# A change to a kernel

A Trainium2 kernel in raw Bass. Each change is traced through the code before it is run; then its result is given, and at the end why.

## The inputs

From the reference program:

~~~python
kernel_name = 'mk_audio_tower_d1_tok_aud1d256_r4_f6013a'
~~~

The reference program's inputs, by name, type and shape:

~~~text
x: float32 [16, 4000]
L0_attn_Wq: float32 [64, 512]
L0_attn_Wk: float32 [64, 512]
L0_attn_Wv: float32 [64, 512]
L0_attn_Wo: float32 [512, 64]
L0_ffn_sW1: float32 [64, 64]
L0_ffn_sb1: float32 [64]
L0_ffn_sW2: float32 [64, 128]
L0_ffn_sb2: float32 [128]
L0_ffn_sW3: float32 [128, 64]
L0_ffn_sb3: float32 [64]
L0_ffn_eW1: float32 [4, 64, 128]
L0_ffn_eb1: float32 [4, 128]
L0_ffn_eW2: float32 [4, 128, 64]
L0_ffn_eb2: float32 [4, 64]
L0_ffn_eW3: float32 [4, 64, 64]
L0_ffn_eb3: float32 [4, 64]
L0_ffn_gW: float32 [64, 4]
L0_ffn_gb: float32 [4]
~~~

## The kernel

This version passes the check below. Parts that the changes do not touch are left out, as marked.

~~~python
from contextlib import ExitStack
import numpy as np
import concourse.bass as bass
from concourse import mybir
ALU = mybir.AluOpType
ACT = mybir.ActivationFunctionType
F32 = mybir.dt.float32
F16 = mybir.dt.float16
I32 = mybir.dt.int32
AX_X = mybir.AxisListType.X
NB, NS = 16, 4000
UP, WIN = 4, 64
HOP = WIN // UP
NW = (UP * (NS - 1) + 1 - WIN) // WIN + 1
P = (NW + 1) // 2
TAP = 2 * HOP + 3
TAPS, TAPS0 = 36, 64
NBIN = WIN // 2 + 1
F, H, E = WIN, 8, 4
R = F // 2
NG = NB // 2
TB = 2 * P
TG = 2 * TB
QSCALE = 64.0
SCORE_SCALE = float(F) ** 0.5 / QSCALE
ALPHA, BETA = 0.12, 0.9
PARTS = ((0, 0, 2), (1, 0, 3), (0, 1, 4), (1, 1, 5), (2, None, 6), (3, None, 6))
EPS = 1e-5
STAGE = 512
OUT_BANK, LAST_BANK = 6, (7, 3)
def columns(sizes):
    at, out = 0, {}
    for name, n in sizes:
        out[name] = (at, at + n)
        at += n
    return out, at
CF, NCF = columns([("interp", 128), ("dft", 128), ("fold4", 128), ("minus_low", 1)])
CH, NCH = columns([("ident", 128), ("spread", 4 * 128)])
WA, NWA = columns([("q", H * F), ("k", H * F), ("v", H * F), ("o", H * F)])
WF, NWF = columns([("w1", E * 128 + F), ("gate", E), ("w2", E * F), ("w2s", 128), ("w3", 3 * F),
                   ("b1", E + 1), ("b2", 3), ("gb", E), ("b3", 2 * F)])
NV = 4 * E + 2
KV = 72
TAP_COLS = (slice(0, 4 * P), slice(4 * P, 8 * P), slice(8 * P, NB * P))
# ... lines 45 to 81 left out
def build(nc, x, cf_in, ch_in, wa_in, wf_in, out, y_dram):
    with ExitStack() as ctx:
        def sb(name, shape, dt=F32):
            return ctx.enter_context(nc.sbuf_tensor(name, shape, dt))
        def sem(name):
            return ctx.enter_context(nc.semaphore(name))
# ... lines 88 to 115 left out
        XT = sb("XT", [128, 3, TG], F16)
        YP = sb("YP", [128, 2, 2, 2, TG], F16)
        YS = sb("YS", [128, 3, H, TG], F16)
        probs = sb("probs", [P, 3, 4, TB])
        ZS = sb("ZS", [128, 2, 2, TG])
        h2 = sb("h2", [P, NB * 2, F])
        ln = sb("ln", [P, 4, F])
        lnsq = sb("lnsq", [P, 4, F])
        lnst = sb("lnst", [P, 6, 4])
        x2 = sb("x2", [P, 4, F])
        x2s = sb("x2s", [P, 2, 4, 2 * F], F16)
        X2T = sb("X2T", [128, NG, TG], F16)
        w1h = sb("w1h", [128, E * 128 + F + E], F16)
        w1l = sb("w1l", [128, E * 128 + F + E], F16)
        wg = sb("wg", [128, 2, E], F16)
        b3h = sb("b3h", [KV, 2 * F], F16)
        b3s = sb("b3s", [KV, 2 * F], F16)
        gt = sb("gt", [P, 5, NB, E])
        gs = sb("gs", [P, 8, NB])
        w16 = sb("w16", [P, NB, KV], F16)
        WT = sb("WT", [KV, NB, P], F16)
        H2r = sb("H2r", [128, 2, 2, TG])
        res = sb("res", [P, 2, 2, 2, F])
        ps = ctx.enter_context(nc.psum_tensor("ps", [128, 8, 512], F32))
        def half_bank(n, rows, tiles):
            return ps[0:rows, n, :].bitcast(F16)[:, 0:tiles * 128].rearrange("p (t n) -> p t n", t=tiles)
        ident16 = ch[:, slice(*CH["ident"])]
# ... lines 143 to 157 left out
        y_out = [[sem(f"y_out{i}_{k}") for k in range(2)] for i in range(2)]
        y_in = [[sem(f"y_in{i}_{k}") for k in range(2)] for i in range(3)]
        yd_mm, yd_hi, yd_lo = (sem(s) for s in ("yd_mm", "yd_hi", "yd_lo"))
        s_mm, s_act, z_mm, z_cp = (sem(s) for s in ("s_mm", "s_act", "z_mm", "z_cp"))
        ao_mm, h2_done = (sem(s) for s in ("ao_mm", "h2_done"))
        mirrored, packed = sem("mirrored"), sem("packed")
        ln_dve, ln_pool, x2s_done, x2t_mm, x2t_cp = (sem(s) for s in ("ln_dve", "ln_pool", "x2s_done", "x2t_mm", "x2t_cp"))
        w1_split, gate_mm, gate_dve, gate_act, b3_hi = (
            sem(s) for s in ("w1_split", "gate_mm", "gate_dve", "gate_act", "b3_hi"))
        route_done, wt_mm, wt_cp = (sem(s) for s in ("route_done", "wt_mm", "wt_cp"))
        l1_mm, l1_act, l1_dve, l2_mm, l2_act = (sem(s) for s in ("l1_mm", "l1_act", "l1_dve", "l2_mm", "l2_act"))
        wb_mm, mix_done, l3_mm, res_done = (
            sem(s) for s in ("wb_mm", "mix_done", "l3_mm", "res_done"))
# ... lines 171 to 174 left out
        def columns_of(b):
            return slice(0, TG) if b is None else slice(b * TB, (b + 1) * TB)
        unit_of = [(bb, half) for half in range(2) for bb in range(2)]
        def spread_bank(g, k):
            return 2 if (g, k) == (NG - 1, 1) else 5
        def shared_banks(g):
            return (0, 1) if g == NG - 1 else (3, 4)
        def y_bank(g, k):
            return 7 if g == 1 or (g, k) == (2, 1) else 6
        def stage_read(eng, g, k):
            eng.wait_ge(y_in[g % 3][k], sum(32 if n < 3 else 64 for n in range(g % 3, g + 1, 3) if n))
        @block.sync
        def _(sp):
            for i, cols in enumerate(TAP_COLS):
                if i == 1:
                    sp.wait_ge(pad_set, 2)
# ... lines 191 to 198 left out
            def send(g, k):
                if g < 3:
                    for hl, ready in enumerate((y_hi, y_lo)):
                        sp.wait_ge(ready, 2 * g + k - 1)
                        sp.dma_start(y_dram[g - 1][hl, k], YP[:, g % 2, hl, k, :]).then_inc(y_part_out[g - 1][k][hl], 16)
                    return
                sp.wait_ge(y_lo, 2 * g + k - 1)
                sp.dma_start(y_dram[g - 1][:, k, :, 0:TG].rearrange("h p n -> p h n"),
                             YP[:, g % 2, :, k, :]).then_inc(y_out[g % 2][k], 16)
# ... lines 208 to 247 left out
        def _(pe):
            mm = nc.tensor.matmul
            def keep_warm(count):
                for _ in range(count):
                    mm(ps[:, 0, :].rearrange("p (a n) -> p a n", a=4), warm[:],
                       warm[:].unsqueeze(1).broadcast_to([128, 4, 128]), start=True, stop=True)
# ... lines 254 to 301 left out
            def x_transpose(g):
# ... lines 303 to 307 left out
                if g >= 1:
                    pe.wait_ge(xt_cp, g)
                if g in (2, 3):
                    pe.wait_ge(y_lo, 2 * g - 2)
                if g >= 4:
                    pe.wait_ge(h2_done, g - 3)
                if g >= 5:
                    pe.wait_ge(x2t_cp, g - 4)
                xt = half_bank(7 if g else 1, 128, 4)
                for i in range(4):
                    for c in range(4):
                        f0 = R // 2 * (c % 2)
                        t = nc.tensor.transpose(xt[R * c:R * c + R, i, 0:P],
                                                xs[:, 4 * g + i, f0:f0 + R // 2, :].rearrange("p f r -> p (f r)"),
                                                ident16[0:P, 0:P])
                t.then_inc(xt_mm, 1)
            def y_project(g, k):
# ... lines 325 to 334 left out
                for i in range(4):
                    last = mm(ps[R * i:R * i + R, y_bank(g, k), 0:TG], scoreP[:, k, 8 * i:8 * i + 8, :].rearrange("p f m -> p (f m)"), XT[:, g % 3, :],
                              start=True, stop=True)
                last.then_inc(y_mm, 1)
            def y_part(i):
                p, b, bank = PARTS[i]
                cols = columns_of(b)
                if i == 0:
                    pe.wait_ge(xt_cp, 1)
                    pe.wait_ge(wprod_lo, 1)
                    pe.wait_ge(wout_cp, 1)
                if i == 5:
                    pe.wait_ge(yd_lo, 5)
                slot = 4 * (p % 2) + 2 * (p // 2)
                mm(ps[:, bank, cols], scoreW[:, slot:slot + 2].rearrange("p h f r -> p (h f r)"), XT[:, 0, cols],
                   start=True, stop=True).then_inc(yd_mm, 1)
            def scores(n):
# ... lines 352 to 357 left out
                if g == 0:
                    key = (2 * bb + cj) * P
                    for i in range(2):
                        pair = 2 * half + i
                        pe.wait_ge(yd_lo, (5 if half else 3 if bb else 1) + i)
                        for hl in range(2):
                            for j in range(2):
                                last = mm(ps[0:P, 2 * (n % 2) + j, i * TB:(i + 1) * TB],
                                          XT[F * j:F * j + F, 0, key:key + P],
                                          YS[F * j:F * j + F, 0, 2 * pair + hl, bb * TB:(bb + 1) * TB],
                                          start=(hl == 0), stop=(hl == 1))
                    last.then_inc(s_mm, 1)
                    return
                for j in range(2):
                    for c in range(4):
                        k0, k1 = R * c, min(R * c + R, P)
                        last = mm(ps[k0:k1, 2 * (n % 2) + j, 0:TG].rearrange("p (h n) -> p h n", h=2),
                                  XT[:, g % 3, (2 * bb + cj) * P + k0:(2 * bb + cj) * P + k1],
                                  YS[:, g % 3, 4 * half + 2 * j:4 * half + 2 * j + 2, bb * TB:(bb + 1) * TB],
                                  start=True, stop=True)
                last.then_inc(s_mm, 1)
            def mix(n):
                g, t = divmod(n, 8)
                u, cj = t // 2, t % 2
                bb, half = unit_of[u]
                keys = P - cj
                pe.wait_ge(s_act, n + 1)
                if cj == 0 and 4 * g + u >= 2:
                    pe.wait_ge(z_cp, 4 * g + u - 1)
                if n in (0, 2):
                    pe.wait_ge(yd_lo, 3 + n // 2)
                for hh in range(4):
                    last = mm(ps[R * hh:R * hh + R, 4 + bb, half * TB:(half + 1) * TB],
                              xn[0:keys, 4 * g + 2 * bb + cj, :], probs[0:keys, n % 3, hh, :],
                              start=(cj == 0), stop=(cj == 1))
                last.then_inc(z_mm, 1)
            def attn_out(g):
                pe.wait_ge(z_cp, 4 * g + 4)
                for t in range(4):
                    for half in range(2):
                        for c in range(4):
                            q0, q1 = R * c, min(R * c + R, P)
                            last = mm(ps[q0:q1, 7, t * F:(t + 1) * F], ZS[:, g % 2, half, t * P + q0:t * P + q1],
                                      outW[:, half, :], start=(half == 0), stop=(half == 1))
                last.then_inc(ao_mm, 1)
            def x2_transpose(g):
                pe.wait_ge(x2s_done, g + 1)
                pe.wait_ge(h2_done, min(g + 2, NG))
                if g == NG - 1:
                    pe.wait_ge(x2t_cp, g)
                xt = half_bank(7, 128, 4)
                for i in range(4):
                    for c in range(4):
                        last = nc.tensor.transpose(xt[R * c:R * c + R, i, 0:P], x2s[:, g % 2, i, R * c:R * c + R],
                                                   ident16[0:P, 0:P])
                last.then_inc(x2t_mm, 1)
            def gates(r):
                bank = 6 + r
                if r == 0:
                    pe.wait_ge(w1_split, 5)
                    pe.wait_ge(y_lo, 2 * NG - 2)
                pe.wait_ge(x2t_cp, 4 * r + 4)
                for i in range(NB):
                    row = NB * r + i
                    last = mm(ps[0:P, bank, 2 * i * E:2 * (i + 1) * E],
                              X2T[:, row // 4, (row % 4) * P:(row % 4 + 1) * P],
                              wg[:].rearrange("p k e -> p (k e)"), start=True, stop=True)
                last.then_inc(gate_mm, 1)
            def routing_T(r):
                pe.wait_ge(route_done, r + 1)
                pe.wait_ge(w16_set, 1)
                wt = half_bank(6 + r, KV, 8)
                for b in range(8):
                    last = nc.tensor.transpose(wt[:, b, 0:P], w16[:, 8 * r + b, :], ident16[0:P, 0:P])
                last.then_inc(wt_mm, 1)
            x_transpose(0)
            for i in range(4):
                y_part(i)
            x_transpose(1)
            for n in range(8 * NG):
# ... lines 438 to 455 left out
                if t == (5 if g == 1 else 4) and 1 <= g < NG - 2:
                    y_project(g + 2, 1)
                if t == (6 if g == 1 else 3) and g >= 1:
                    if g + 2 < NG:
                        pe.wait_ge(xt_cp, g + 3)
                    else:
                        pe.wait_ge(x2t_cp, g - 2)
                    attn_out(g - 1)
                if t == 7 and g >= 2:
                    x2_transpose(g - 2)
                if n == 8 * (NG - 2) + 1:
                    gates(0)
            for n in (8 * NG - 2, 8 * NG - 1):
                mix(n)
            def layer1(g, e):
                n = (E + 1) * g + e
                if n >= 3:
                    pg, pu = divmod(n - 3, E + 1)
                    if pu < 3:
                        pe.wait_ge(l1_act, 3 * pg + pu + 1)
                    else:
                        pe.wait_ge(l1_dve, 2 * pg + pu - 2)
                for k, w in enumerate((w1h, w1l)):
                    for c in range(2):
                        if e < E:
                            last = mm(ps[F * c:F * c + F, n % 3, 0:TG], w[:, e * 128 + F * c:e * 128 + F * c + F],
                                      X2T[:, g, :], start=(k == 0), stop=(k == 1))
                        else:
                            last = mm(ps[F * c:F * c + F, n % 3, 0:TB].rearrange("p (b n) -> p b n", b=2),
                                      w[:, E * 128:E * 128 + F],
                                      X2T[:, g, :].rearrange("p (b c n) -> p b c n", b=2, c=2)[:, :, c, :],
                                      start=(k == 0), stop=(k == 1))
                last.then_inc(l1_mm, 1)
            def layer2(g, k):
                if g >= 1 and k == 0:
                    pe.wait_ge(l2_act, 3 * g)
                if k < 2:
                    pe.wait_ge(l1_act, 3 * g + (2, 3)[k])
                    if k == 1:
                        pe.wait_ge(l1_dve, 2 * g + 1)
                    for j in range(2):
                        e = 2 * k + j
                        last = mm(ps[F * j:F * j + F, 3 + k, 0:TG],
                                  wf[:, WF["w2"][0] + e * F:WF["w2"][0] + (e + 1) * F], H1[:, g % 2, e, :],
                                  start=True, stop=True)
                else:
                    if g < NG - 1:
                        pe.wait_ge(l2_act, 3 * g + 2)
                    pe.wait_ge(l1_dve, 2 * g + 2)
                    for m in range(2):
                        for c in range(2):
                            at = WF["w2s"][0] + F * m
                            last = mm(ps[F * m:F * m + F, shared_banks(g)[c], 0:TB], wf[F * c:F * c + F, at:at + F],
                                      H1[F * c:F * c + F, g % 2, E, 0:TB], start=True, stop=True)
                last.then_inc(l2_mm, 1)
            def spread(g, k):
                m = 2 * g + k
# ... lines 513 to 518 left out
                for c in range(2):
                    for e in range(2):
                        at = CH["spread"][0] + (2 * k + c) * 128 + F * e
                        o = ps[F * e:F * e + F, spread_bank(g, k), 0:TG].rearrange("p (b c n) -> p b c n", b=2, c=2)[:, :, c, :]
                        last = mm(o, ch[0:KV, at:at + F], WT[:, 2 * g:2 * g + 2, :], start=True, stop=True)
                last.then_inc(wb_mm, 1)
            def layer3(g):
                pe.wait_ge(mix_done, 2 * g + 2)
# ... lines 527 to 529 left out
                for t in range(4):
# ... lines 531 to 541 left out
                    if t == 3 or (g == NG - 1 and t == 1):
                        last.then_inc(l3_mm, 1)
            pe.wait_ge(w1_split, 5)
            pe.wait_ge(s_act, 8 * NG)
            for e in range(3):
                layer1(0, e)
            pe.wait_ge(x2t_cp, NG - 2)
            attn_out(NG - 1)
            for e in range(3, E + 1):
                layer1(0, e)
            routing_T(0)
            for g in range(NG + 1):
                if g < NG:
# ... lines 555 to 587 left out
        def parts(rows):
            return xs[:, rows, :, 0], xs[:, rows, :, 1], xn[:, rows, :]
# ... lines 590 to 592 left out
            def __init__(self, eng, s):
                self.eng, self.s, self.n = eng, s, 0
            def done(self, ins):
                ins.then_inc(self.s, 1)
                self.n += 1
                return self.n
            def wait(self, n=None):
                self.eng.wait_ge(self.s, self.n if n is None else n)
        @block.vector
        def _(dve):
# ... lines 603 to 615 left out
            def wide(row, rows, n, of):
                return of[:, row, rows].unsqueeze(2).broadcast_to([P, rows.stop - rows.start, n])
            def peaks(rows):
                return mag[:, rows, NBIN:NBIN + 1].broadcast_to([P, rows.stop - rows.start, NBIN])
            def power(rows, q):
                dve.wait_ge(sq_done, q)
                dve1_at["power", rows.start] = st.done(
                    v.tensor_tensor(spec2[:, rows, 1:NBIN - 1], spec2[:, rows, 1:NBIN - 1],
                                    spec2[:, rows, NBIN:F], ALU.add))
            def over(rows):
                dve1_at["over", rows.start] = st.done(
                    v.scalar_tensor_tensor(masked[:, rows, :], peaks(rows), -ALPHA, mag[:, rows, 0:NBIN],
                                           ALU.mult, ALU.add))
            def distance(rows):
                st.wait(st.done(v.tensor_tensor(masked[:, rows, :], masked[:, rows, :], mag[:, rows, 0:NBIN], ALU.mult)))
                dve1_at["dist", rows.start] = st.done(
                    v.scalar_tensor_tensor(dist[:, rows, :], peaks(rows), -BETA, masked[:, rows, :],
                                           ALU.mult, ALU.add))
# ... lines 634 to 650 left out
            def soft_minimum(rows):
                st.wait()
                dve1_at["token", rows.start] = st.done(
                    v.tensor_tensor(tok[:, rows, 0:NBIN], masked[:, rows, :], dist[:, rows, :], ALU.subtract))
            def total(rows, of, plus=0.0):
                st.wait()
                if plus:
                    st.done(v.scalar_tensor_tensor(norm[:, 1, rows], of[:, rows, 0], -plus, of[:, rows, R],
                                                   ALU.add, ALU.add))
                else:
                    st.done(v.tensor_tensor(norm[:, 1, rows], of[:, rows, 0], of[:, rows, R], ALU.add))
                st.wait(st.done(v.tensor_reduce(norm[:, 0, rows], of[:, rows, 0:NBIN], AX_X, ALU.add)))
                st.done(v.scalar_tensor_tensor(norm[:, 2, rows], norm[:, 0, rows], 2.0, norm[:, 1, rows],
                                               ALU.mult, ALU.subtract))
            def centre(rows):
                st.wait()
                dve1_at["centred", rows.start] = st.done(
                    v.scalar_tensor_tensor(mag[:, rows, 0:NBIN], wide(2, rows, NBIN, norm), -1.0 / F,
                                           tok[:, rows, 0:NBIN], ALU.mult, ALU.add))
            def square(rows):
                st.wait()
                st.done(v.tensor_tensor(masked[:, rows, :], mag[:, rows, 0:NBIN], mag[:, rows, 0:NBIN], ALU.mult))
            def variance(rows):
                st.wait()
                dve1_at["variance", rows.start] = st.done(
                    v.tensor_scalar(norm[:, 3, rows], norm[:, 2, rows], 1.0 / F, EPS, ALU.mult, ALU.add))
# ... lines 677 to 696 left out
            def x_take(g):
                dve.wait_ge(xt_mm, g + 1)
                if g >= 3:
                    dve.wait_ge(s_mm, 8 * (g - 2))
                v.tensor_copy(XT[:, g % 3, :].rearrange("p (t n) -> p t n", t=4),
                              half_bank(7 if g else 1, 128, 4)[:, :, 0:P]).then_inc(xt_cp, 1)
            def y_cast(g, k):
                m = 2 * g + k - 2
                dve.wait_ge(y_mm, m + 1)
                if g in (3, 4):
                    dve.wait_ge(y_part_out[g - 3][k][0], 16)
                if g >= 5:
                    dve.wait_ge(y_out[g % 2][k], 16 * ((g - 3) // 2))
                v.tensor_copy(YP[:, g % 2, 0, k, :], ps[:, y_bank(g, k), 0:TG]).then_inc(y_hi, 1)
            def y_rest(g, k):
                m = 2 * g + k - 2
                dve.wait_ge(y_hi, m + 1)
                if g in (3, 4):
                    dve.wait_ge(y_part_out[g - 3][k][1], 16)
                v.tensor_tensor(YP[:, g % 2, 1, k, :], ps[:, y_bank(g, k), 0:TG], YP[:, g % 2, 0, k, :],
                                ALU.subtract).then_inc(y_lo, 1)
            def y_take(g, k):
                y_cast(g, k)
                y_rest(g, k)
            def z_take(g, u):
                bb, half = unit_of[u]
                dve.wait_ge(z_mm, 8 * g + 2 * u + 2)
                if g >= 2:
                    dve.wait_ge(ao_mm, g - 1)
                v.tensor_copy(ZS[:, g % 2, half, bb * TB:(bb + 1) * TB],
                              ps[:, 4 + bb, half * TB:(half + 1) * TB]).then_inc(z_cp, 1)
            def add_attention(g):
                rows = slice(4 * g, 4 * g + 4)
                dve.wait_ge(ao_mm, g + 1)
                dve.wait_ge(mirrored, 2)
                v.scalar_tensor_tensor(h2[:, rows, :], ps[0:P, 7, 0:4 * F].rearrange("p (t f) -> p t f", f=F), 0.0,
                                       tok[:, rows, :], ALU.max, ALU.add).then_inc(h2_done, 1)
            def centre2(g):
                rows = slice(4 * g, 4 * g + 4)
                dve.wait_ge(h2_done, g + 1)
                v.tensor_reduce(lnst[:, 0, :], h2[:, rows, :], AX_X, ALU.add).then_inc(ln_dve, 1)
                dve.wait_ge(ln_dve, 3 * g + 1)
                if g >= 1:
                    dve.wait_ge(x2s_done, g)
                v.scalar_tensor_tensor(ln[:], lnst[:, 0, :].unsqueeze(2).broadcast_to([P, 4, F]), -1.0 / F,
                                       h2[:, rows, :], ALU.mult, ALU.add).then_inc(ln_dve, 1)
            def squares2(g):
                dve.wait_ge(ln_pool, 5 * g + 1)
                v.tensor_reduce(lnst[:, 2, :], lnsq[:], AX_X, ALU.add).then_inc(ln_dve, 1)
            def x2_take(g):
                dve.wait_ge(x2t_mm, g + 1)
                v.tensor_copy(X2T[:, g, :].rearrange("p (t n) -> p t n", t=4),
                              half_bank(7, 128, 4)[:, :, 0:P]).then_inc(x2t_cp, 1)
            gst = Steps(dve, gate_dve)
            def step(ins):
                gst.wait(gst.done(ins))
            def per_token(row):
                return gs[:, row].unsqueeze(2).broadcast_to([P, NB, E])
            def gate_logits(r):
                if r:
                    dve.wait_ge(wt_mm, r)
                dve.wait_ge(gate_mm, r + 1)
                gb = wf[0:P, slice(*WF["gb"])].unsqueeze(1).broadcast_to([P, NB, E])
                step(v.tensor_reduce(gt[:, 0], ps[0:P, 6 + r, 0:2 * NB * E].rearrange("p (t k e) -> p t e k", k=2, e=E),
                                     AX_X, ALU.add))
                step(v.tensor_tensor(gt[:, 0], gt[:, 0], gb, ALU.add))
                step(v.tensor_reduce(gs[:, 0], gt[:, 0], AX_X, ALU.max))
                gst.done(v.tensor_tensor(gt[:, 0], gt[:, 0], per_token(0), ALU.subtract))
                gate_at["logits", r] = gst.n
            def gate_softmax(r):
                dve.wait_ge(gate_act, 4 * r + 2)
                step(v.reciprocal(gt[:, 2], gt[:, 2]))
                step(v.tensor_tensor(gt[:, 1], gt[:, 1], gt[:, 2], ALU.mult))
                gst.done(v.tensor_reduce(gs[:, 1], gt[:, 1], AX_X, ALU.add))
            def gate_scale(r):
                gst.wait()
                step(v.reciprocal(gs[:, 2], gs[:, 1]))
                gst.done(v.tensor_tensor(gt[:, 1], gt[:, 1], per_token(2), ALU.mult))
            def count_wins(d):
                gst.wait()
                gst.done(v.tensor_tensor(gt[:, 0, :, 0:E - d], gt[:, 0, :, 0:E - d], gt[:, 1 + d, :, 0:E - d], ALU.add))
                gst.wait()
                gst.done(v.tensor_tensor(gt[:, 0, :, d:E], gt[:, 0, :, d:E], gt[:, 1 + d, :, 0:E - d], ALU.subtract))
            def gate_wins_near(r):
                gst.wait()
                for e in range(E):
                    gst.done(v.memset(gt[:, 0, :, e], float(e)))
                for d in range(1, E):
                    gst.done(v.tensor_tensor(gt[:, 1 + d, :, 0:E - d], gt[:, 1, :, 0:E - d], gt[:, 1, :, d:E], ALU.is_ge))
                count_wins(1)
            def gate_wins_far(r):
                for d in range(2, E):
                    count_wins(d)
            def gate_gap(r):
                gst.wait()
                gst.done(v.tensor_scalar(gt[:, 2], gt[:, 0], float(E - 1), None, ALU.is_equal))
                step(v.tensor_scalar(gt[:, 3], gt[:, 0], float(E - 2), None, ALU.is_equal))
                step(v.tensor_tensor(gt[:, 4], gt[:, 2], gt[:, 3], ALU.subtract))
                step(v.tensor_tensor(gt[:, 4], gt[:, 4], gt[:, 1], ALU.mult))
                gst.done(v.tensor_reduce(gs[:, 4], gt[:, 4], AX_X, ALU.add))
                gate_at["gap", r] = gst.n
            def gate_rows(r):
                dve.wait_ge(gate_act, 4 * r + 4)
                gst.done(v.tensor_tensor(gt[:, 2], gt[:, 2], per_token(5), ALU.mult))
                step(v.tensor_tensor(gt[:, 3], gt[:, 3], per_token(6), ALU.mult))
                step(v.tensor_tensor(gt[:, 0], gt[:, 2], gt[:, 3], ALU.add))
                wv = w16[:, 8 * r:8 * r + 8, 0:2 * NV].rearrange("p b (c v) -> p b c v", c=2)
                weight = gt[:, 0].rearrange("p (b c) e -> p b c e", c=2)
                for k in (0, 2 * E):
                    gst.done(v.tensor_copy(wv[:, :, :, k:k + E], weight))
                step(v.memset(wv[:, :, :, 4 * E:NV], 1.0))
                gst.done(v.tensor_tensor(wv[:, :, :, E:2 * E], weight, wv[:, :, :, 0:E], ALU.subtract))
                v.tensor_tensor(wv[:, :, :, 3 * E:4 * E], weight, wv[:, :, :, 0:E], ALU.subtract).then_inc(route_done, 1)
            def routing_take(r):
                dve.wait_ge(wt_mm, r + 1)
                v.tensor_copy(WT[:, 8 * r:8 * r + 8, :], half_bank(6 + r, KV, 8)[:, :, 0:P]).then_inc(wt_cp, 1)
            def part_low(i):
                p, b, bank = PARTS[i]
                cols = columns_of(b)
                dve.wait_ge(yd_hi, i + 1)
                v.tensor_tensor(YS[:, 0, 2 * p + 1, cols], ps[:, bank, cols], YS[:, 0, 2 * p, cols],
                                ALU.subtract).then_inc(yd_lo, 1)
# ... lines 819 to 855 left out
            for g in range(2, NG):
# ... lines 857 to 875 left out
                if g == NG - 1:
                    gate_gap(0)
                if g == NG - 2:
                    gate_softmax(0)
                    gate_scale(0)
                z_take(g, 2)
                x2_take(g - 2)
                squares2(g - 1)
            z_take(NG - 1, 3)
            gate_rows(0)
            def relu1(g, e):
                n = (E + 1) * g + e
                dve.wait_ge(l1_mm, n + 1)
                if g >= 2:
                    dve.wait_ge(l2_mm, 3 * (g - 1))
                wide1 = TG if e < E else TB
                v.tensor_scalar(H1[:, g % 2, e, 0:wide1], ps[:, n % 3, 0:wide1],
                                wf[:, WF["b1"][0] + e:WF["b1"][0] + e + 1],
                                0.0, ALU.add, ALU.max).then_inc(l1_dve, 1)
            def weigh(g, k):
                dve.wait_ge(l2_act, 3 * g + k + 1)
                dve.wait_ge(wb_mm, 2 * g + k + 1)
                if g >= 2:
                    dve.wait_ge(l3_mm, g - 1)
                v.tensor_tensor(H2[:, g % 2, k, :], H2r[:, g % 2, k, :], ps[:, spread_bank(g, k), 0:TG], ALU.mult).then_inc(mix_done, 1)
            def finish_last(b):
                dve.wait_ge(l3_mm, NG + b)
                if b == 0:
                    dve.wait_ge(out_done[1], 32 * (NG // 2 - 1))
                rows = slice(2 * NB - 4 + 2 * b, 2 * NB - 2 + 2 * b)
                v.tensor_tensor(res[:, 1, b], ps[0:P, LAST_BANK[b], 2 * b * F:2 * (b + 1) * F].rearrange("p (t f) -> p t f", f=F),
                                h2[:, rows, :], ALU.add).then_inc(res_done, 1)
            def finish(g):
                dve.wait_ge(l3_mm, g + 1)
                if g >= 2:
                    dve.wait_ge(out_done[g % 2], 32 * (g // 2))
                v.tensor_tensor(res[:, g % 2].rearrange("p b c f -> p (b c) f"),
                                ps[0:P, OUT_BANK, 0:4 * F].rearrange("p (t f) -> p t f", f=F),
                                h2[:, 4 * g:4 * g + 4, :], ALU.add).then_inc(res_done, 1)
# ... lines 915 to 956 left out
        def _(act):
# ... lines 958 to 967 left out
            def spectrum_square(q):
                act.wait_ge(dft_mm, q + 1)
                fn(spec2[:, 8 * q:8 * q + 8, :], ps[0:P, q, :].rearrange("p (t f) -> p t f", f=F),
                   ACT.Square).then_inc(sq_done, 1)
# ... lines 972 to 976 left out
            spectrum_square(3)
            act.wait_ge(dve1, dve1_at["peak"])
            fn(mag[:, first, :], spec2[:, first, 0:NBIN + 1], ACT.Sqrt).then_inc(act1, 1)
            act.wait_ge(dve1, dve1_at["power", rest.start])
            fn(mag[:, others, 0:NBIN], spec2[:, others, 0:NBIN], ACT.Sqrt).then_inc(act1, 1)
            def mask(rows):
                act.wait_ge(dve1, dve1_at["over", rows.start])
                fn(masked[:, rows, :], masked[:, rows, :], ACT.Sigmoid).then_inc(act1, 1)
            def distance_plus(rows):
                act.wait_ge(dve1, dve1_at["dist", rows.start])
                fn(dist[:, rows, :], dist[:, rows, :], ACT.Exp).then_inc(idle_set, 1)
                act.wait_ge(idle_set, {0: 2, 8: 3}[rows.start])
                fn(dist[:, rows, :], dist[:, rows, :], ACT.Ln, bias=1.0).then_inc(act1, 1)
            mask(first)
            act.wait_ge(wfold_mm, 1)
            fn(wkT[:].rearrange("p a n -> p (a n)"), ps[:, 5, 0:H // 2 * R], ACT.Copy).then_inc(wk_cp, 1)
            mask(others)
            distance_plus(first)
            distance_plus(others)
            act.wait_ge(vfold_mm, 1)
            fn(wvT[:].rearrange("p h n -> p (h n)"), ps[0:F, 3, 0:H * R], ACT.Copy).then_inc(wv_cp, 1)
            act.wait_ge(wprod_mm, 1)
            fn(scoreW[:].rearrange("p (i s) f r -> p i (s f r)", i=2), ps[:, 6:8, 0:4 * F],
               ACT.Copy, scale=QSCALE).then_inc(wprod_hi, 1)
            fn(idle[:, 2:3], idle[:, 0:1], ACT.Sigmoid)
            act.wait_ge(wout_mm, 1)
            fn(outW[:].rearrange("p a f -> p (a f)"), ps[:, 2, 0:2 * F], ACT.Copy).then_inc(wout_cp, 1)
            def part_high(i):
                p, b, bank = PARTS[i]
                cols = columns_of(b)
                act.wait_ge(yd_mm, i + 1)
                fn(YS[:, 0, 2 * p, cols], ps[:, bank, cols], ACT.Copy).then_inc(yd_hi, 1)
            for i in range(4):
                part_high(i)
            def gate_sigmoids(r):
                act.wait_ge(gate_dve, gate_at["logits", r])
                fn(gt[:, 1], gt[:, 0], ACT.Sigmoid).then_inc(gate_act, 1)
                fn(gt[:, 2], gt[:, 0], ACT.Sigmoid, scale=-1.0).then_inc(gate_act, 1)
            def gap_sigmoids(r):
                act.wait_ge(gate_dve, gate_at["gap", r])
                fn(gs[:, 5], gs[:, 4], ACT.Sigmoid).then_inc(gate_act, 1)
                fn(gs[:, 6], gs[:, 4], ACT.Sigmoid, scale=-1.0).then_inc(gate_act, 1)
            for n in range(8 * NG):
                act.wait_ge(s_mm, n + 1)
                if n >= 3:
                    act.wait_ge(z_mm, n - 2)
                fn(probs[:, n % 3].rearrange("p (j h) n -> p j (h n)", j=2), ps[0:P, 2 * (n % 2):2 * (n % 2) + 2, 0:TG],
                   ACT.Sigmoid, scale=SCORE_SCALE).then_inc(s_act, 1)
                if n in (0, 2):
                    part_high(4 + n // 2)
                if n in (6, 7):
                    hl = n - 6
                    act.wait_ge((y_hi, y_lo)[hl], 3)
                    act.dma_start(y_dram[1][hl, 0], YP[:, 0, hl, 0, :]).then_inc(y_part_out[1][0][hl], 16)
                if n == 8 * (NG - 2) + 4:
                    gate_sigmoids(0)
                if n == 8 * (NG - 1) + 7:
                    gap_sigmoids(0)
            def relu1(g, e):
                n = (E + 1) * g + e
                act.wait_ge(l1_mm, n + 1)
                if g >= 2:
                    act.wait_ge(l2_mm, 3 * (g - 1))
                fn(H1[:, g % 2, e, :], ps[:, n % 3, 0:TG], ACT.Relu,
                   bias=wf[:, WF["b1"][0] + e:WF["b1"][0] + e + 1]).then_inc(l1_act, 1)
            def relu2(g, k):
                n = 3 * g + k
                act.wait_ge(l2_mm, n + 1)
                if g >= 2:
                    act.wait_ge(l3_mm, g - 1)
                if k < 2:
                    dst, src = H2r[:, g % 2, k, :], ps[:, 3 + k, 0:TG]
# ... lines 1049 to 1056 left out
            for g in range(NG):
                for k in range(3):
# ... lines 1059 to 1063 left out
                    if g == 3 and k == 1:
                        gap_sigmoids(1)
            act.wait_ge(res_done, NG + 1)
            act.dma_start(out[NB - 2:NB, NW - 1, :].rearrange("(a b) f -> a b f", a=1),
                          res[P - 1:P, 1, :, 0, :]).then_inc(out_done[1], 16)
        @block.gpsimd
        def _(pool):
            v = nc.gpsimd
            v.memset(warm[:], 0.0).then_inc(warm_set, 1)
            v.memset(tapsT[:, 8 * P:NB * P], 0.0).then_inc(pad_pool, 1)
            v.memset(half_neg[:], -0.5).then_inc(half_set, 1)
            v.memset(idle[:], 0.0).then_inc(idle_set, 1)
            v.memset(w16[:, :, 2 * NV:KV], 0.0).then_inc(w16_set, 1)
            pool.wait_ge(half_set, 1)
            def inverse_deviation(rows, of):
                pool.wait_ge(dve1, dve1_at["variance", of.start])
                v.tensor_tensor(norm[:, 4, rows], norm[:, 3, rows], half_neg[0:P, rows],
                                ALU.pow).then_inc(rstd_done, 1)
            def split_rows(g):
                rows = slice(4 * g, 4 * g + 4)
                pool.wait_ge(rstd_done, min(g + 2, 7))
                v.tensor_tensor(xn[:, rows, :], mag[:, rows, 0:R],
                                norm[:, 4, rows].unsqueeze(2).broadcast_to([P, 4, R]), ALU.mult).then_inc(xn_pool, 1)
                high, low, full = parts(rows)
                pool.wait_ge(xn_pool, 2 * g - 1)
                v.tensor_copy(high, full).then_inc(xn_pool, 1)
                pool.wait_ge(xn_pool, 2 * g)
                v.tensor_tensor(low, full, high, ALU.subtract).then_inc(xs_pool, 1)
            def norm2(g):
                pool.wait_ge(ln_dve, 3 * g + 2)
                v.tensor_tensor(lnsq[:], ln[:], ln[:], ALU.mult).then_inc(ln_pool, 1)
                pool.wait_ge(ln_dve, 3 * g + 3)
                v.tensor_scalar(lnst[:, 3, :], lnst[:, 2, :], 1.0 / F, EPS, ALU.mult, ALU.add).then_inc(ln_pool, 1)
                pool.wait_ge(ln_pool, 5 * g + 2)
                v.tensor_tensor(lnst[:, 4, :], lnst[:, 3, :], half_neg[0:P, 0:4], ALU.pow).then_inc(ln_pool, 1)
                pool.wait_ge(ln_pool, 5 * g + 3)
                v.tensor_tensor(x2[:], ln[:], lnst[:, 4, :].unsqueeze(2).broadcast_to([P, 4, F]),
                                ALU.mult).then_inc(ln_pool, 1)
                pool.wait_ge(ln_pool, 5 * g + 4)
                if g >= 2:
                    pool.wait_ge(x2t_mm, g - 1)
                v.tensor_copy(x2s[:, g % 2, :, 0:F], x2[:]).then_inc(ln_pool, 1)
                pool.wait_ge(ln_pool, 5 * g + 5)
                v.tensor_tensor(x2s[:, g % 2, :, F:2 * F], x2[:], x2s[:, g % 2, :, 0:F],
                                ALU.subtract).then_inc(x2s_done, 1)
            pool.wait_ge(dve1, dve1_at["squares", first.start])
            for g in range(2):
                rows = slice(4 * g, 4 * g + 4)
                v.tensor_tensor(norm[:, 4, rows], norm[:, 2, rows], half_neg[0:P, rows], ALU.pow).then_inc(rstd_done, 1)
            pool.wait_ge(rstd_done, 2)
            v.tensor_scalar(norm[:, 4, 4:8], norm[:, 4, 4:8], float(F) ** 0.5, None, ALU.mult).then_inc(rstd_done, 1)
            split_rows(1)
            pool.wait_ge(wprod_lo, 1)
            for k in range(2):
                v.tensor_copy(scoreP[:, k].rearrange("p f (j i) -> p i j f", i=2),
                              scoreW[:, :, :, 0].rearrange("p (i a j) f -> p i a j f", i=2, a=2)[:, :, k]).then_inc(packed, 1)
            pool.wait_ge(act1, 6)
            v.tensor_tensor(tok[:, later, 0:NBIN], masked[:, later, :], dist[:, later, :],
                            ALU.subtract).then_inc(token_pool, 1)
            def square_rows(rows):
                v.tensor_tensor(masked[:, rows, :], mag[:, rows, 0:NBIN], mag[:, rows, 0:NBIN],
                                ALU.mult).then_inc(square_pool, 1)
            pool.wait_ge(dve1, dve1_at["total", third.start])
            v.tensor_scalar(norm[:, 5, third], norm[:, 2, third], 1.0 / F, None, ALU.mult).then_inc(centre_pool, 1)
            pool.wait_ge(centre_pool, 1)
            v.tensor_tensor(mag[:, third, 0:NBIN], tok[:, third, 0:NBIN],
                            norm[:, 5, third].unsqueeze(2).broadcast_to([P, third.stop - third.start, NBIN]),
                            ALU.subtract).then_inc(centre_pool, 1)
            pool.wait_ge(centre_pool, 2)
            square_rows(third)
            inverse_deviation(slice(8, 12), third)
            split_rows(2)
            inverse_deviation(slice(12, 16), third)
            split_rows(3)
            pool.wait_ge(dve1, dve1_at["centred", later.start])
            square_rows(later)
            pool.wait_ge(token_pool, 1)
            for rows in (slice(0, 16), later):
                v.tensor_copy(tok[:, rows, NBIN:F], tok[:, rows, NBIN - 2:0:-1]).then_inc(mirrored, 1)
            inverse_deviation(slice(16, 20), later)
            split_rows(4)
            pool.wait_ge(ffn_w_in, 16)
            v.tensor_copy(w1h[:], wf[:, 0:E * 128 + F + E]).then_inc(w1_split, 1)
            pool.wait_ge(w1_split, 1)
            v.tensor_tensor(w1l[:], wf[:, 0:E * 128 + F + E], w1h[:], ALU.subtract).then_inc(w1_split, 1)
            b3 = wf[0:KV, slice(*WF["b3"])]
            v.tensor_copy(b3h[:], b3).then_inc(b3_hi, 1)
            pool.wait_ge(b3_hi, 1)
            v.tensor_scalar(b3h[:], b3h[:], cf[0:KV, slice(*CF["minus_low"])], None, ALU.mult).then_inc(b3_hi, 1)
            pool.wait_ge(b3_hi, 2)
# ... lines 1154 to 1164 left out
def stacked(*blocks):
    return np.concatenate([a for a, n in blocks for _ in range(n)], axis=0)
def kernel(**inputs):
# ... lines 1168 to 1176 left out
    def put(name, at, rows, block):
        c0 = WF[name][0] + at
        wf[rows:rows + block.shape[0], c0:c0 + block.shape[1]] = block
# ... lines 1180 to 1207 left out
    aps = [nc.dram_tensor(n, v.shape, mybir.dt.from_np(v.dtype), kind="ExternalInput").ap() for n, v in arrays.items()]
    out = nc.dram_tensor("tower_out", (NB, NW, F), F32, kind="ExternalOutput").ap()
    y_stage = [nc.dram_tensor(f"y_stage{g}", (2, 2, 128, TG if g < 3 else STAGE), F16, kind="Internal").ap()
# ... lines 1211 to 1215 left out
~~~

## The check

Each version is built for the chip and then run in the instruction-level simulator with its race detector on. The run must end, and the outputs must be finite and agree with the reference within bounds. A version can fail by a data race, a semaphore race, a deadlock, NaN or inf, wrong values, a read of memory that it has not written, or a refusal by the build. The simulator fills memory that was never written with NaN and refuses most reads of bytes that still belong to an earlier tile.

## Change 1, to the kernel above

~~~diff
--- before.py
+++ after.py
@@ -26,6 +26,7 @@
 ALPHA, BETA = 0.12, 0.9
 PARTS = ((0, 0, 2), (1, 0, 3), (0, 1, 4), (1, 1, 5), (2, None, 6), (3, None, 6))
 EPS = 1e-5
+NX = NG - 2
 STAGE = 512
 OUT_BANK, LAST_BANK = 6, (7, 3)
 def columns(sizes):
@@ -123,8 +124,8 @@
         lnsq = sb("lnsq", [P, 4, F])
         lnst = sb("lnst", [P, 6, 4])
         x2 = sb("x2", [P, 4, F])
-        x2s = sb("x2s", [P, 2, 4, 2 * F], F16)
-        X2T = sb("X2T", [128, NG, TG], F16)
+        x2s = sb("x2s", [128, 2, 4, 2 * F], F16)
+        X2T = sb("X2T", [128, NG, 4, 128], F16)
         w1h = sb("w1h", [128, E * 128 + F + E], F16)
         w1l = sb("w1l", [128, E * 128 + F + E], F16)
         wg = sb("wg", [128, 2, E], F16)
@@ -161,7 +162,8 @@
         s_mm, s_act, z_mm, z_cp = (sem(s) for s in ("s_mm", "s_act", "z_mm", "z_cp"))
         ao_mm, h2_done = (sem(s) for s in ("ao_mm", "h2_done"))
         mirrored, packed = sem("mirrored"), sem("packed")
-        ln_dve, ln_pool, x2s_done, x2t_mm, x2t_cp = (sem(s) for s in ("ln_dve", "ln_pool", "x2s_done", "x2t_mm", "x2t_cp"))
+        ln_dve, ln_pool, x2s_done, x2t_mm, x2t_cp, x2t_in, x2s_pad = (
+            sem(s) for s in ("ln_dve", "ln_pool", "x2s_done", "x2t_mm", "x2t_cp", "x2t_in", "x2s_pad"))
         w1_split, gate_mm, gate_dve, gate_act, b3_hi = (
             sem(s) for s in ("w1_split", "gate_mm", "gate_dve", "gate_act", "b3_hi"))
         route_done, wt_mm, wt_cp = (sem(s) for s in ("route_done", "wt_mm", "wt_cp"))
@@ -181,6 +183,13 @@
             return (0, 1) if g == NG - 1 else (3, 4)
         def y_bank(g, k):
             return 7 if g == 1 or (g, k) == (2, 1) else 6
+        def x2_ready(eng, g):
+            if g < NX:
+                eng.wait_ge(x2t_in, 16 * (g + 1))
+            else:
+                eng.wait_ge(x2t_cp, g - NX + 1)
+        def x2_cols(g):
+            return X2T[:, g, :, 0:P]
         def stage_read(eng, g, k):
             eng.wait_ge(y_in[g % 3][k], sum(32 if n < 3 else 64 for n in range(g % 3, g + 1, 3) if n))
         @block.sync
@@ -311,8 +320,6 @@
                     pe.wait_ge(y_lo, 2 * g - 2)
                 if g >= 4:
                     pe.wait_ge(h2_done, g - 3)
-                if g >= 5:
-                    pe.wait_ge(x2t_cp, g - 4)
                 xt = half_bank(7 if g else 1, 128, 4)
                 for i in range(4):
                     for c in range(4):
@@ -404,11 +411,11 @@
                 pe.wait_ge(x2s_done, g + 1)
                 pe.wait_ge(h2_done, min(g + 2, NG))
                 if g == NG - 1:
-                    pe.wait_ge(x2t_cp, g)
+                    pe.wait_ge(x2t_cp, 1)
                 xt = half_bank(7, 128, 4)
                 for i in range(4):
                     for c in range(4):
-                        last = nc.tensor.transpose(xt[R * c:R * c + R, i, 0:P], x2s[:, g % 2, i, R * c:R * c + R],
+                        last = nc.tensor.transpose(xt[R * c:R * c + R, i, 0:P], x2s[0:P, g % 2, i, R * c:R * c + R],
                                                    ident16[0:P, 0:P])
                 last.then_inc(x2t_mm, 1)
             def gates(r):
@@ -416,11 +423,13 @@
                 if r == 0:
                     pe.wait_ge(w1_split, 5)
                     pe.wait_ge(y_lo, 2 * NG - 2)
-                pe.wait_ge(x2t_cp, 4 * r + 4)
+                x2_ready(pe, NX - 1 if r else 3)
+                if r:
+                    x2_ready(pe, NG - 1)
                 for i in range(NB):
                     row = NB * r + i
                     last = mm(ps[0:P, bank, 2 * i * E:2 * (i + 1) * E],
-                              X2T[:, row // 4, (row % 4) * P:(row % 4 + 1) * P],
+                              X2T[:, row // 4, row % 4, 0:P],
                               wg[:].rearrange("p k e -> p (k e)"), start=True, stop=True)
                 last.then_inc(gate_mm, 1)
             def routing_T(r):
@@ -459,16 +468,16 @@
                     if g + 2 < NG:
                         pe.wait_ge(xt_cp, g + 3)
                     else:
-                        pe.wait_ge(x2t_cp, g - 2)
+                        pe.wait_ge(h2_done, g - 1)
                     attn_out(g - 1)
-                if t == 7 and g >= 2:
-                    x2_transpose(g - 2)
-                if n == 8 * (NG - 2) + 1:
+                if n == 8 * (NG - 2) + 3:
                     gates(0)
             for n in (8 * NG - 2, 8 * NG - 1):
                 mix(n)
             def layer1(g, e):
                 n = (E + 1) * g + e
+                if e == 0:
+                    x2_ready(pe, g)
                 if n >= 3:
                     pg, pu = divmod(n - 3, E + 1)
                     if pu < 3:
@@ -478,12 +487,12 @@
                 for k, w in enumerate((w1h, w1l)):
                     for c in range(2):
                         if e < E:
-                            last = mm(ps[F * c:F * c + F, n % 3, 0:TG], w[:, e * 128 + F * c:e * 128 + F * c + F],
-                                      X2T[:, g, :], start=(k == 0), stop=(k == 1))
+                            last = mm(ps[F * c:F * c + F, n % 3, 0:TG].rearrange("p (t n) -> p t n", t=4), w[:, e * 128 + F * c:e * 128 + F * c + F],
+                                      x2_cols(g), start=(k == 0), stop=(k == 1))
                         else:
                             last = mm(ps[F * c:F * c + F, n % 3, 0:TB].rearrange("p (b n) -> p b n", b=2),
                                       w[:, E * 128:E * 128 + F],
-                                      X2T[:, g, :].rearrange("p (b c n) -> p b c n", b=2, c=2)[:, :, c, :],
+                                      X2T[:, g].rearrange("p (b c) n -> p b c n", c=2)[:, :, c, 0:P],
                                       start=(k == 0), stop=(k == 1))
                 last.then_inc(l1_mm, 1)
             def layer2(g, k):
@@ -545,7 +554,7 @@
             pe.wait_ge(s_act, 8 * NG)
             for e in range(3):
                 layer1(0, e)
-            pe.wait_ge(x2t_cp, NG - 2)
+            pe.wait_ge(h2_done, NG - 1)
             attn_out(NG - 1)
             for e in range(3, E + 1):
                 layer1(0, e)
@@ -744,9 +753,8 @@
                 dve.wait_ge(ln_pool, 5 * g + 1)
                 v.tensor_reduce(lnst[:, 2, :], lnsq[:], AX_X, ALU.add).then_inc(ln_dve, 1)
             def x2_take(g):
-                dve.wait_ge(x2t_mm, g + 1)
-                v.tensor_copy(X2T[:, g, :].rearrange("p (t n) -> p t n", t=4),
-                              half_bank(7, 128, 4)[:, :, 0:P]).then_inc(x2t_cp, 1)
+                dve.wait_ge(x2t_mm, g - NX + 1)
+                v.tensor_copy(x2_cols(g), half_bank(7, 128, 4)[:, :, 0:P]).then_inc(x2t_cp, 1)
             gst = Steps(dve, gate_dve)
             def step(ins):
                 gst.wait(gst.done(ins))
@@ -879,7 +887,6 @@
                     gate_softmax(0)
                     gate_scale(0)
                 z_take(g, 2)
-                x2_take(g - 2)
                 squares2(g - 1)
             z_take(NG - 1, 3)
             gate_rows(0)
@@ -1016,6 +1023,11 @@
                 act.wait_ge(gate_dve, gate_at["gap", r])
                 fn(gs[:, 5], gs[:, 4], ACT.Sigmoid).then_inc(gate_act, 1)
                 fn(gs[:, 6], gs[:, 4], ACT.Sigmoid, scale=-1.0).then_inc(gate_act, 1)
+            def x2_turn(g):
+                if g == 0:
+                    act.wait_ge(x2s_pad, 1)
+                act.wait_ge(x2s_done, g + 1)
+                act.dma_start_transpose(X2T[:, g], x2s[:, g % 2].rearrange("p t c -> p (t c)")).then_inc(x2t_in, 16)
             for n in range(8 * NG):
                 act.wait_ge(s_mm, n + 1)
                 if n >= 3:
@@ -1028,7 +1040,9 @@
                     hl = n - 6
                     act.wait_ge((y_hi, y_lo)[hl], 3)
                     act.dma_start(y_dram[1][hl, 0], YP[:, 0, hl, 0, :]).then_inc(y_part_out[1][0][hl], 16)
-                if n == 8 * (NG - 2) + 4:
+                if n % 8 == 7 and 2 <= n // 8:
+                    x2_turn(n // 8 - 2)
+                if n == 8 * (NG - 2) + 6:
                     gate_sigmoids(0)
                 if n == 8 * (NG - 1) + 7:
                     gap_sigmoids(0)
@@ -1074,6 +1088,7 @@
             v.memset(half_neg[:], -0.5).then_inc(half_set, 1)
             v.memset(idle[:], 0.0).then_inc(idle_set, 1)
             v.memset(w16[:, :, 2 * NV:KV], 0.0).then_inc(w16_set, 1)
+            v.memset(x2s[:], 0.0).then_inc(x2s_pad, 1)
             pool.wait_ge(half_set, 1)
             def inverse_deviation(rows, of):
                 pool.wait_ge(dve1, dve1_at["variance", of.start])
@@ -1100,11 +1115,13 @@
                 v.tensor_tensor(x2[:], ln[:], lnst[:, 4, :].unsqueeze(2).broadcast_to([P, 4, F]),
                                 ALU.mult).then_inc(ln_pool, 1)
                 pool.wait_ge(ln_pool, 5 * g + 4)
+                if g == 0:
+                    pool.wait_ge(x2s_pad, 1)
                 if g >= 2:
-                    pool.wait_ge(x2t_mm, g - 1)
-                v.tensor_copy(x2s[:, g % 2, :, 0:F], x2[:]).then_inc(ln_pool, 1)
+                    x2_ready(pool, g - 2)
+                v.tensor_copy(x2s[0:P, g % 2, :, 0:F], x2[:]).then_inc(ln_pool, 1)
                 pool.wait_ge(ln_pool, 5 * g + 5)
-                v.tensor_tensor(x2s[:, g % 2, :, F:2 * F], x2[:], x2s[:, g % 2, :, 0:F],
+                v.tensor_tensor(x2s[0:P, g % 2, :, F:2 * F], x2[:], x2s[0:P, g % 2, :, 0:F],
                                 ALU.subtract).then_inc(x2s_done, 1)
             pool.wait_ge(dve1, dve1_at["squares", first.start])
             for g in range(2):
~~~

### Trace

1. The hunks in order.
 - Constants: `NX = NG - 2`.
 - Buffers: `x2s` grows from P to 128 rows; `X2T` becomes `[128, NG, 4, 128]`.
 - New semaphores `x2t_in` and `x2s_pad`; helpers `x2_ready` and `x2_cols`.
 - `x_transpose`: the `x2t_cp` wait goes. `x2_transpose`: wait on `x2t_cp` becomes 1, rows `0:P`.
 - `gates`: waits through `x2_ready`. PE loop: `attn_out` waits `h2_done`, the in-loop `x2_transpose` goes, `gates(0)` moves from n=49 to n=51.
 - `layer1`: `x2_ready` at e=0 and new views. `attn_out(NG - 1)` waits `h2_done`.
 - DVE: `x2_take` counts from NX; the in-loop call goes.
 - Activation queue: new `x2_turn` with a DMA transpose, +16 on `x2t_in`; `gate_sigmoids(0)` moves from n=52 to n=54.
 - Pool: memset of `x2s`, waits on `x2s_pad` and `x2_ready`.

2. Numbers: NW = 15933//64 + 1 = 249, P = 125, TB = 250, TG = 500, NG = 8, NX = 6. `X2T` grows by 8·12·2 = 192 bytes a partition and `x2s` by none, so space hardly moves.

3. Is the transpose operand legal? `x2s[:, g % 2]` viewed as `p (t c)` is 128 × 512 of fp16, and the destination is 128 × 4 × 128 in SBUF. The Trainium skill asks for an HWDGE queue, a 2-byte dtype, an SBUF destination, partitions in multiples of 16 and 32-byte alignment. The ACT queue and the dtype fit, as do the 128 rows; slots are 1024 bytes. Only ACT issues transposes in the printed lines, so no second stream is visible. The exact block order of the builder is not described; the shapes agree with out[p,t,n] = in[n,128t+p].

4. Are rows 125..127 written before the transpose reads them? `v.memset(x2s[:], 0.0).then_inc(x2s_pad, 1)` fills all 128 rows. `norm2(0)` waits `x2s_pad` 1 before the first `x2s` write and `x2_turn(0)` waits it as well. The unused columns 125..127 of `X2T` are zeros, and the readers take `0:P`.

5. Views in `layer1`. PSUM `0:TG` as `p (t n)`, t=4, is 4 × 125; `x2_cols(g)` is 4 × 125. For e = E, `X2T[:, g]` as `(b c) n` gives 2 × 125 after `[:, :, c, 0:P]`, matching `0:TB` as b=2. Shapes agree.

6. Bank 7 after the removals. The old `x2t_cp` waits guarded reads by `x2_take` of groups 0..5, which no longer use bank 7. `x_transpose(g)` for g ≥ 4 still waits `h2_done` g-3. At g=6, `attn_out(5)` waits `h2_done` 5, the read of `attn_out(4)`. At the end `attn_out(7)` waits `h2_done` 7. `x2_transpose(6)` waits `h2_done` 8 and `x2_transpose(7)` waits `x2t_cp` 1; `gates(1)` waits `x2t_cp` 2 through `x2_ready(pe, 7)`. Bank 7 is ordered. The calls for groups 6 and 7 lie in lines left out; two takes, 1 and 2, fit what remained outside the loop.

7. Could the moved gate work block? `gates(0)` at n=51 waits `x2t_in` 64, from `x2_turn(3)` at ACT n=47, which needs `x2s_done` 4, from `norm2(3)` after `squares2(3)` at the end of DVE trip 4. That chain lies earlier. `gate_sigmoids(0)` after n=54 needs scores(54) and z_mm 52 (mix(51)). `gate_softmax(0)` stands before `z_take(6, 2)`; mix(52) needs only z_cp 25. The position of `z_take(6, 0)` and `gate_logits(0)` is in lines left out, so no cycle is shown by the printed ones.

8. Pool and ACT: `norm2(g)` waits `x2_ready(g-2)`; `x2_turn(g-2)` sits at ACT n = 8g+7 and `squares2(g)` at the end of DVE trip g+1, so the wait reaches an earlier turn. For g=7, `x2_ready(5)` wants 96, six transposes of 16. Totals agree.

9. Can two transposes be in flight on `x2t_in` at once? `x2_turn(0)` is issued after ACT n=23, `x2_turn(1)` after n=31. `x2_turn(1)` waits only `x2s_done` 2. That comes from `norm2(1)`, which has no `x2_ready` since the line is under `if g >= 2`. Its slot is the other half of `x2s`, so no reuse forces completion either.

10. Could another path order them? ACT between n=24 and n=31 waits `s_mm` and `z_mm`. PE in trips 2 and 3 reads no `x2t_in`; its first such wait is `gates(0)` at n=51. DVE in these trips waits `ln_pool` and `x2s_done`; the first pool instruction behind `x2t_in` 16 is the `x2s` copy in `norm2(2)`, after `ln_dve` 9, which comes from `squares2(2)` at the end of DVE trip 3, after `z_take(3, 2)` with z_mm 30. Nothing printed makes scores(31) depend on that copy. The hidden part of `scores` for g=3 was in place before `x2t_in` existed and is not shown changed, so it cannot wait on it. Hence issue of `x2_turn(1)` is not ordered after completion of `x2_turn(0)`.

11. What does the wait then prove? `norm2(2)` waits `x2t_in` ≥ 16 and overwrites `x2s` slot 0, the source of transpose 0. Both transposes may be posting increments by then. The Trainium skill states that HWDGE completion is not FIFO per issuing engine and that with two DMAs in flight on one semaphore early engine completions of the later one can fill the count; it asks for one semaphore per in-flight slot. Thus 16 can be reached by increments of transpose 0 and transpose 1 mixed.

12. Does it recur? `x2_turn(2)` needs `x2s_done` 3, which follows `x2_ready(0)`; that orders it behind transpose 0, not 1. So pool's wait for 32 in `norm2(3)` has transposes 1 and 2 as possible sources. `gates(0)` waiting 64 is sound, since `x2_turn(4)` at n=55 needs scores issued after it. Transposes 4 and 5 overlap again under the wait for 80 in `norm2(6)`. By contrast `y_out[g % 2][k]` is split by parity.

13. Weighing: shapes, padding, bank 7 and the totals close. The remaining fault is the shared count `x2t_in`: waits of 16, 32 and 80 can be met by different transposes' increments. The overwrite of `x2s` under a running transpose is its consequence, so the semaphore race should be reported first. The doubt is whether the detector treats one queue's transposes as ordered.

Verdict before the run: it fails with a semaphore race (chance of passing: 23 in 100).

### Result

The version failed with a semaphore race.

~~~text
SemaphoreRace: Pool (I-3698) waits for semaphore $179 x2t_in >= 16, which can be met by Activation (I-3300) (incremented it to 16) and also by Activation (I-3326) (incremented it to 32): on hardware the wait may pass after either.
~~~

## Trying a fix

Step 11 found this: Pool I-3698 is the wait for 16 in `norm2(2)`; Activation I-3300 and I-3326 are `x2_turn(0)` and `x2_turn(1)`. Each `x2s` slot gets its own count, and `gates` then waits for groups of both parities.

~~~diff
--- before.py
+++ after.py
@@ -163,6 +163,7 @@
         ao_mm, h2_done = (sem(s) for s in ("ao_mm", "h2_done"))
         mirrored, packed = sem("mirrored"), sem("packed")
-        ln_dve, ln_pool, x2s_done, x2t_mm, x2t_cp, x2t_in, x2s_pad = (
-            sem(s) for s in ("ln_dve", "ln_pool", "x2s_done", "x2t_mm", "x2t_cp", "x2t_in", "x2s_pad"))
+        ln_dve, ln_pool, x2s_done, x2t_mm, x2t_cp, x2s_pad = (
+            sem(s) for s in ("ln_dve", "ln_pool", "x2s_done", "x2t_mm", "x2t_cp", "x2s_pad"))
+        x2t_in = [sem(f"x2t_in{i}") for i in range(2)]
         w1_split, gate_mm, gate_dve, gate_act, b3_hi = (
             sem(s) for s in ("w1_split", "gate_mm", "gate_dve", "gate_act", "b3_hi"))
@@ -186,5 +187,5 @@
         def x2_ready(eng, g):
             if g < NX:
-                eng.wait_ge(x2t_in, 16 * (g + 1))
+                eng.wait_ge(x2t_in[g % 2], 16 * (g // 2 + 1))
             else:
                 eng.wait_ge(x2t_cp, g - NX + 1)
@@ -424,7 +425,6 @@
                     pe.wait_ge(w1_split, 5)
                     pe.wait_ge(y_lo, 2 * NG - 2)
-                x2_ready(pe, NX - 1 if r else 3)
-                if r:
-                    x2_ready(pe, NG - 1)
+                for n in range(4 * r, 4 * r + 4):
+                    x2_ready(pe, n)
                 for i in range(NB):
                     row = NB * r + i
@@ -1028,5 +1028,5 @@
                     act.wait_ge(x2s_pad, 1)
                 act.wait_ge(x2s_done, g + 1)
-                act.dma_start_transpose(X2T[:, g], x2s[:, g % 2].rearrange("p t c -> p (t c)")).then_inc(x2t_in, 16)
+                act.dma_start_transpose(X2T[:, g], x2s[:, g % 2].rearrange("p t c -> p (t c)")).then_inc(x2t_in[g % 2], 16)
             for n in range(8 * NG):
                 act.wait_ge(s_mm, n + 1)
~~~

Transposes g and g+2 share a count, and `x2_turn(g + 2)` needs `x2s_done` from `norm2(g + 2)`, which first waits for transpose g. Each parity reaches 48. In `gates` all four groups are named. One semaphore is added. The remaining risk is a fault the race hid: the transpose's block order or the moved gate work against left-out lines. Chance of passing: 83 in 100.

The patched version passed the check.

The pass confirms the split; it was not run on a chip. The patch cures the fault, and transposes of opposite parity may still overlap. In `gates` the waits for the four groups order no more than the waits for 64 and 96 did.

## Why change 1 failed

The deciding rule is the Trainium skill's: a DMA's 16 sums engines that finish independently, so two DMAs in flight on one semaphore can fill a count together. Before the change PE's transposes were counted on `x2t_mm`, by one engine in order, so Pool's wait was unambiguous. By that page a chip could be harmed too (not run): Pool could overwrite slot 0 of `x2s` while transpose 0 still reads it.

The trace in hindsight. Steps 9 to 11 decided it. One clause of step 12 is false: `x2_ready(0)` does not order `x2_turn(2)` behind transpose 0 in the failing version, since it is the very wait for 16 that step 11 found ambiguous; only the split makes it do so. Step 12's list is short by at least one: the wait for 48 in `norm2(4)` is exposed as well, since `x2_turn(3)` needs only `x2s_done` 4, behind the wait for 32. Step 4's clause that the unused columns of `X2T` are zeros holds only for groups 0 to 5: in groups 6 and 7 `x2_take` writes `x2_cols(g)` alone, and no printed line writes those columns; the readers take `0:P`, so nothing follows from it. The result settles step 13's doubt for this wait: the detector does not take the increments of these two transposes from one queue on `x2t_in` as ordered. The overwrite of `x2s`, named there as a consequence, is closed in the patched version by the same split. Steps 6, 7 and 10 leaned partly on left-out lines; the pass shows no fault there in the simulator. The failing run reported only the wait for 16, not those for 32, 48 and 80.

To carry over. When several DMAs increment one semaphore, check for each wait whether a DMA that it does not count can be issued before the ones that it counts have completed. If it can, use one semaphore per in-flight slot, or make the later DMA's issue wait for the earlier ones.
